# A change to a kernel

A Trainium2 kernel in Tile for eight cores. Each change is traced through the code before it is run; then its result is given, and at the end why.

## The inputs

From the reference program:

~~~python
kernel_name = 'mk_decoder_preln_d1_seqx_r8_f1b4e3'
~~~

The reference program's inputs, by name, type and shape, before any split over the cores:

~~~text
x: bfloat16 [32, 128, 128]
ctx_1024: bfloat16 [32, 128, 128]
L0_attn_Wq: bfloat16 [128, 128]
L0_attn_bq: bfloat16 [128]
L0_attn_Wk: bfloat16 [128, 128]
L0_attn_bk: bfloat16 [128]
L0_attn_Wv: bfloat16 [128, 128]
L0_attn_bv: bfloat16 [128]
L0_attn_Wo: bfloat16 [128, 128]
L0_attn_bo: bfloat16 [128]
L0_xattn_Wq: bfloat16 [128, 128]
L0_xattn_bq: bfloat16 [128]
L0_xattn_Wk: bfloat16 [128, 128]
L0_xattn_bk: bfloat16 [128]
L0_xattn_Wv: bfloat16 [128, 128]
L0_xattn_bv: bfloat16 [128]
L0_ffn_centroids: bfloat16 [8, 128]
L0_ffn_w1: bfloat16 [8, 128, 512]
L0_ffn_b1: bfloat16 [8, 512]
L0_ffn_w2: bfloat16 [8, 512, 128]
L0_ffn_b2: bfloat16 [8, 128]
L0_ffn_gamma: bfloat16 [8, 128]
L0_ffn_beta: bfloat16 [8, 128]
~~~

## The kernel

This version passes the check below. Parts that the changes do not touch are left out, as marked.

~~~python
from concourse import bass, mybir
F32 = mybir.dt.float32
F16 = mybir.dt.float16
BF = mybir.dt.bfloat16
AF = mybir.ActivationFunctionType
ALU = mybir.AluOpType
AX = mybir.AxisListType
EPS = 1e-5
B = 4
E = 8
CAP = 128
def input_shard_spec():
    s = (("core_a", "core_b", "hbm"), None, None)
    return {"x": s, "ctx_1024": s}
def run_interleaved(gens):
    t = 0
    live = list(gens)
    while live:
        nxt = []
        for s, g in live:
            if s <= t:
                try:
                    next(g)
                except StopIteration:
                    continue
            nxt.append((s, g))
        live = nxt
        t += 1
def kernel(tc, ins, outs):
    nc = tc.nc
    out = outs[0]
    with (
        tc.sbuf_pool(name="const", bufs=1) as cp,
        tc.sbuf_pool(name="work", bufs=4) as wp,
        tc.psum_pool(name="ps", bufs=1) as pp,
    ):
        def big():
# ... lines 38 to 55 stand in the diff
            t = cp.tile(shape, dt, name=name)
            eng.dma_start(out=t[:], in_=src)
            return t
        nc.scalar.preload_act_table_set("natural_log_exp_and_others")
        x = ld(nc.sync, "x", ins["x"].rearrange("b s d -> s b d"), [128, B, 128])
        wq = ld(nc.sync, "wq", ins["L0_attn_Wq"][:, :], [128, 128])
        wk = ld(nc.sync, "wk", ins["L0_attn_Wk"][:, :], [128, 128])
        bq = ld(nc.scalar, "bq", col("L0_attn_bq"), [128, 1])
        wo = ld(nc.sync, "wo", ins["L0_attn_Wo"][:, :], [128, 128])
        wv = ld(nc.sync, "wv", ins["L0_attn_Wv"][:, :], [128, 128])
        bv = ld(nc.scalar, "bv", col("L0_attn_bv"), [128, 1])
        bob = ld(nc.scalar, "bob", row("L0_attn_bo").broadcast_to([128, 128]), [128, 128])
        ctx = ld(nc.sync, "ctx", ins["ctx_1024"].rearrange("b s d -> s b d"), [128, B, 128])
        xwk = ld(nc.sync, "xwk", ins["L0_xattn_Wk"][:, :], [128, 128])
        xwv = ld(nc.sync, "xwv", ins["L0_xattn_Wv"][:, :], [128, 128])
        xwq = ld(nc.sync, "xwq", ins["L0_xattn_Wq"][:, :], [128, 128])
        w1 = ld(nc.sync, "w1", ins["L0_ffn_w1"].rearrange("e d f -> d e f"), [128, E, 512])
        w2 = ld(nc.sync, "w2", ins["L0_ffn_w2"].rearrange("e (p c) d -> p e c d", c=4), [128, E, 4, 128])
        ident = cp.tile([128, 128], BF, name="ident")
        nc.vector.memset(ident[:], 0.0)
        nc.gpsimd.affine_select(out=ident[:], in_=ident[:], compare_op=ALU.not_equal, fill=1.0, base=0,
                                pattern=[[-1, 128]], channel_multiplier=1)
        ones = cp.tile([128, 128], BF, name="ones")
# ... lines 79 to 85 stand in the diff
        nc.gpsimd.affine_select(out=hm4[:], in_=hm4[:], compare_op=ALU.is_ge, fill=0.0, base=0,
                                pattern=[[-8, 4], [-32, 4]], channel_multiplier=1)
        nc.gpsimd.affine_select(out=hm4[:], in_=hm4[:], compare_op=ALU.is_ge, fill=0.0, base=7,
                                pattern=[[8, 4], [32, 4]], channel_multiplier=-1)
        identf = cp.tile([128, 128], F32, name="identf")
        nc.vector.tensor_copy(identf[:], ident[:])
        lt = cp.tile([128, 128], BF, name="lt")
        nc.gpsimd.affine_select(out=lt[:], in_=ones[:], compare_op=ALU.is_gt, fill=0.0, base=0,
                                pattern=[[1, 128]], channel_multiplier=-1)
        xbk = ld(nc.gpsimd, "xbk", col("L0_xattn_bk"), [128, 1])
        xbq = ld(nc.gpsimd, "xbq", col("L0_xattn_bq"), [128, 1])
        xbvb = ld(nc.gpsimd, "xbvb", row("L0_xattn_bv").broadcast_to([128, 128]), [128, 128])
# ... lines 98 to 106 left out
        iota = cp.tile([128, E * CAP], F16, name="iota")
        nc.gpsimd.iota(iota[:], pattern=[[1, E * CAP]], base=1, channel_multiplier=0,
                       allow_small_or_imprecise_dtypes=True)
        iotap = cp.tile([128, E], F32, name="iotap")
        nc.gpsimd.iota(iotap[:], pattern=[[CAP, E]], base=1, channel_multiplier=1,
# ... lines 112 to 115 left out
        nc.gpsimd.iota(crz[0:1, 1, :], pattern=[[CAP, E]], base=0, channel_multiplier=0,
                       allow_small_or_imprecise_dtypes=True)
        va = cp.tile([128, B, 16, 9], BF, name="va")
        nc.vector.memset(va[:], 1.0)
        sel = cp.tile([128, E, 128], BF, name="sel")
        nc.vector.tensor_scalar(out=sel[:], in0=ident[:, 0:8].unsqueeze(2).broadcast_to([128, E, 128]),
                                scalar1=1.0 / 128, scalar2=None, op0=ALU.mult)
        hm1 = cp.tile([128, 4], F32, name="hm1")
        nc.vector.tensor_reduce(out=hm1[:], in_=hm4[:], axis=AX.X, op=ALU.add)
        A = cp.tile([128, 128], BF, name="A")
        ac = cp.tile([128, 1], F32, name="ac")
        Bv = cp.tile([128, 128], BF, name="Bv")
        cvo = cp.tile([128, 128], F32, name="cvo")
# ... lines 129 to 162 stand in the diff
        yT = cp.tile([128, B, 128], BF, name="yT")
        vo = cp.tile([128, B, 128], BF, name="vo")
        x1 = cp.tile([128, B, 128], F32, name="x1")
        SC = 1.0 / (128.0 ** 0.5)
        SX = 1.0 / (8.0 ** 0.5)
# ... lines 168 to 226 stand in the diff
        w3 = cp.tile([128, 3, 128], BF, name="w3")
        KT = cp.tile([128, B, 128], BF, name="KT")
        ctxT = cp.tile([128, B, 128], BF, name="ctxT")
        def prep_ctx():
            p = big()[:, 0:256].bitcast(BF).rearrange("p (k d) -> p k d", k=4)
            for k, t in enumerate((xwk, xwv, xwq)):
                nc.tensor.transpose(p[:, k, :], t[:], ident[:])
            nc.scalar.copy(w3[:], p[:, 0:3, :])
            nc.gpsimd.tensor_copy(xbf[:, 0:1], xbk[:])
            nc.gpsimd.tensor_copy(xbf[:, 1:2], xbq[:])
            yield
            p = big()[:, 0:256].bitcast(BF).rearrange("p (k d) -> p k d", k=4)
            for b in range(B):
                nc.tensor.transpose(p[:, b, :], ctx[:, b, :], ident[:])
            nc.scalar.copy(ctxT[:], p[:])
            yield
            p = big()
            nc.tensor.matmul(p[:], w3[:, 0, :], ctxT[:], start=True, stop=True)
            nc.scalar.activation(KT[:].rearrange("p b k -> p (b k)"), p[:], AF.Identity, bias=xbf[:, 0:1])
            p = big()[:].rearrange("p (b d) -> p b d", b=B)
            for b in range(B):
                nc.tensor.matmul(p[:, b, :], ctxT[:, b, :], w3[:, 1, :], start=True, stop=True)
            yield
            for c in range(4):
                nc.gpsimd.tensor_scalar(out=KTm[:, c, :, :], in0=KT[:], scalar1=hm1[:, c:c + 1], scalar2=0.0,
                                        op0=ALU.mult, op1=ALU.add)
            for b in range(B):
                nc.vector.tensor_tensor(out=va[:, b, :, 0:8], in0=p[:, b, :].rearrange("p (h i) -> p h i", i=8),
                                        in1=xbvb[:].rearrange("p (h i) -> p h i", i=8), op=ALU.add)
                yield
        w1p = cp.tile([128, E, 4, 128], BF, name="w1p")
        cpT = cp.tile([128, E], F32, name="cpT")
        def prep_ffn():
            cm = cp.tile([8, 2], F32, name="cm")
            cst = cp.tile([8, 6], F32, name="cst")
            nc.vector.bn_stats(out=cst[:], in_=cent[:])
            nc.vector.bn_aggr(out=cm[:], in_=cst[:])
# ... lines 264 to 270 stand in the diff
            nc.gpsimd.tensor_tensor(out=gb[:, 1, :], in0=bet[:], in1=gam[:], op=ALU.subtract)
            for k in range(2):
                nc.tensor.transpose(p[:, 8 + 8 * k:16 + 8 * k], gb[:, k, :], identf[:8, :8])
            nc.vector.tensor_copy(cpT[:], p[:, 0:8])
            gT = cp.tile([128, 2, 8], F32, name="gT")
            nc.vector.tensor_copy(gT[:, 0, :], p[:, 8:16])
            nc.vector.tensor_scalar(out=gT[:, 1, :], in0=p[:, 16:24], scalar1=1.0 / 128, scalar2=None, op0=ALU.mult)
            nc.gpsimd.tensor_scalar(out=b2z[:], in0=b2z[:], scalar1=128.0, scalar2=0.0, op0=ALU.mult, op1=ALU.add)
            yield
            for e in range(E):
                p = big()
                M = wp.tile([128, 128], BF, name="M")
                nc.gpsimd.tensor_scalar(out=M[:], in0=ident[:], scalar1=gT[:, 0, e:e + 1],
                                        scalar2=gT[:, 1, e:e + 1], op0=ALU.mult, op1=ALU.add)
                nc.tensor.matmul(p[:], M[:], w1[:, e, :], start=True, stop=False)
                nc.tensor.matmul(p[:], sel[:, e, :], b1z[:], start=False, stop=True)
                (nc.scalar.copy if e % 2 == 0 else nc.vector.tensor_copy)(
                    w1p[:, e, :, :].rearrange("p c f -> p f c"), p[:].rearrange("p (f c) -> p f c", c=4))
                yield
# ... lines 290 to 299 stand in the diff
        rzx = cp.tile([128, B, 16], F32, name="rzx")
        st = {}
        def exps(b, qb, ee):
            for j in range(4):
                p = big()
                for c in range(4):
                    nc.tensor.matmul(p[:, 128 * c:128 * c + 128], KTm[32 * j:32 * j + 32, c, b, :],
                                     qb[32 * j:32 * j + 32, :], start=True, stop=True, tile_position=(32 * j, 0))
                nc.scalar.activation(ee[:, 4 * j:4 * j + 4, :], p[:].rearrange("p (c q) -> p c q", q=128), AF.Exp,
                                     scale=SX)
        def exps_safe(b, qb, ee):
            for j in range(4):
                p = big()
                nc.tensor.matmul(p[:], qb[32 * j:32 * j + 32, :], KTm[32 * j:32 * j + 32, :, b, :], start=True,
                                 stop=True, tile_position=(32 * j, 0))
                nm = wp.tile([128, 4], F32, name="nm")
                nc.vector.tensor_reduce(out=nm[:], in_=p[:].rearrange("p (c k) -> p c k", k=128), axis=AX.X,
                                        op=ALU.max)
                nc.vector.tensor_scalar(out=nm[:], in0=nm[:], scalar1=-SX, scalar2=None, op0=ALU.mult)
                pn = wp.tile([128, 4, 128], BF, name="pn")
                for c in range(4):
                    nc.scalar.activation(pn[:, c, :], p[:, 128 * c:128 * c + 128], AF.Exp, bias=nm[:, c:c + 1],
                                         scale=SX)
                t = big()[:, 0:256].bitcast(BF).rearrange("p (c q) -> p c q", c=4)
# ... lines 324 to 405 stand in the diff
        Gov = cp.tile([128, B, NO * CAP], BF, name="Gov")
        pvb = cp.tile([128, B, 128], F16, name="pvb")
        ov = cp.tile([128, 4, 8], F32, name="ov")
        zer = cp.tile([128, 8], F32, name="zer")
        nc.vector.memset(zer[:], 0.0)
        eov = cp.tile([128, 4], F32, name="eov")
        eoi = cp.tile([128, 4], mybir.dt.int32, name="eoi")
        oho = cp.tile([128, B, 8], F32, name="oho")
        pvv = cp.tile([128, B, 8], F32, name="pvv")
        pov = cp.tile([128, B], F32, name="pov")
        GT = cp.tile([128, NB, B * 128], BF, name="GT")
        xsT = cp.tile([128, NB, CAP], BF, name="xsT")
        ys = cp.tile([128, NB, 128], BF, name="ys")
        mine = cp.tile([128, B, 128], BF, name="mine")
        def new_rk():
            rk = acc()[:, 0:16 * (B + 1)].rearrange("p (b t e) -> p b t e", t=2, e=8)
            nc.tensor.matmul(rk, ones[:], crz[:].unsqueeze(1).broadcast_to([128, B + 1, 2, 8]), start=True, stop=True,
                             skip_group_check=True)
            st["rk"] = rk
        def overflow():
            tot = st["rk"][:, B, 0, :]
            nc.vector.tensor_scalar(out=ov[:, 0, :], in0=tot, scalar1=128.5, scalar2=None, op0=ALU.is_gt)
            nc.vector.scalar_tensor_tensor(out=ov[:, 0, :], in0=tot, scalar=256.5, in1=ov[:, 0, :], op0=ALU.is_gt,
                                           op1=ALU.add)
            nc.vector.scalar_tensor_tensor(out=ov[:, 0, :], in0=tot, scalar=384.5, in1=ov[:, 0, :], op0=ALU.is_gt,
                                           op1=ALU.add)
            nc.vector.tensor_tensor_scan(out=ov[:, 1, :], data0=ov[:, 0, :], data1=zer[:], initial=0.0, op0=ALU.add,
                                         op1=ALU.add)
            nc.vector.scalar_tensor_tensor(out=ov[:, 2, :], in0=ov[:, 0, :], scalar=-1.0, in1=ov[:, 1, :],
                                           op0=ALU.mult, op1=ALU.add)
            yield
# ... lines 437 to 443 stand in the diff
                nc.vector.tensor_scalar(out=ov[:, 3, :], in0=ov[:, 1, :], scalar1=o + 0.5, scalar2=0.0, op0=ALU.is_lt,
                                        op1=ALU.add, accum_out=eov[:, o:o + 1])
            nc.vector.tensor_scalar(out=eoi[:, 0:NO], in0=eov[:, 0:NO], scalar1=float(E - 1), scalar2=None,
                                    op0=ALU.min)
            yield
            st["eregs"] = [nc.values_load(eoi[0:1, o:o + 1], engines=[mybir.EngineType.PE], min_val=0, max_val=E - 1,
                                          skip_runtime_bounds_check_because="clamped to E - 1 just above")
                           for o in range(NO)]
            nc.vector.tensor_reduce(out=pov[:], in_=pvv[:], axis=AX.X, op=ALU.add)
            yield
            p = big()
            for b in range(B):
                nc.vector.tensor_scalar(out=Gov[:, b, :], in0=iota[:, 0:NO * CAP], scalar1=pov[:, b:b + 1],
                                        scalar2=None, op0=ALU.is_equal)
                nc.tensor.transpose(p[:, 128 * b:128 * b + 128], pov[:, b:b + 1].broadcast_to([128, 128]), identf[:])
            nc.scalar.copy(pvb[:].rearrange("p b t -> p (b t)"), p[:])
            yield
            g = big()
            for b in range(B):
                nc.tensor.matmul(g[:, 0:NO * CAP], xh1[:, b, :], Gov[:, b, :], start=(b == 0), stop=(b == B - 1))
            nc.scalar.copy(xsT[:, E:NB, :], g[:, 0:NO * CAP].rearrange("p (e s) -> p e s", e=NO))
            yield
        def gather():
            for half in range(2):
                g = big()
                for b in range(B):
                    nc.tensor.matmul(g[:], xh1[:, b, :], G[:, b, 512 * half:512 * half + 512], start=(b == 0),
                                     stop=(b == B - 1))
                nc.scalar.copy(xsT[:, 4 * half:4 * half + 2, :].rearrange("p e s -> p (e s)"), g[:, 0:256])
                nc.vector.tensor_copy(xsT[:, 4 * half + 2:4 * half + 4, :].rearrange("p e s -> p (e s)"),
                                      g[:, 256:512])
                yield
        def expert(k):
# ... lines 477 to 479 left out
                SL = sel[:, k, :]
            else:
                r = st["eregs"][k - E]
                W1 = lambda c: w1p[:, bass.ds(r, 1), c, :]
                W2 = lambda c: w2[:, bass.ds(r, 1), c, :]
                SL = sel[:, bass.ds(r, 1), :]
            h = big()
            for c in range(4):
                nc.tensor.matmul(h[:, 128 * c:128 * c + 128], W1(c), xsT[:, k, :], start=True, stop=True)
# ... lines 489 to 495 stand in the diff
            pb = posbc if k < E else pvb
            nc.vector.tensor_scalar(out=GT[:, k, :], in0=pb[:].rearrange("p b t -> p (b t)"),
                                    scalar1=iotap[:, k % E:k % E + 1], scalar2=None, op0=ALU.is_equal)
            nc.vector.tensor_copy(ys[:, k, :], p[:, 0:128])
            yield
            y = st["y"]
            for b in range(B):
                nc.tensor.matmul(y[:, b, :], GT[:, k, 128 * b:128 * b + 128], ys[:, k, :],
                                 start=(k == 0 and b == 0), stop=(k == NB - 1), skip_group_check=True)
            yield
        def experts():
            st["y"] = acc()[:].rearrange("p (b d) -> p b d", b=B)
            run_interleaved([(k, expert(k)) for k in range(NB)])
            y = st["y"]
            for b in range(B):
                nc.vector.scalar_tensor_tensor(out=mine[:, b, :], in0=y[:, b, :], scalar=alpha[:, b:b + 1],
                                               in1=sf[:, b, :], op0=ALU.mult, op1=ALU.add)
        good = cp.tile([128, 2, B * 16], F32, name="good")
        goodb = cp.tile([128, B * 16], BF, name="goodb")
        flag = cp.tile([128, 1], F32, name="flag")
        flagi = cp.tile([128, 1], mybir.dt.int32, name="flagi")
        LO, HI = 1e-25, 1e25
        def guard():
            z = rzx[:].rearrange("p b h -> p (b h)")
# ... lines 520 to 550 stand in the diff
            cc.remote_dma_broadcast_einops(every[:], mine[:].rearrange("p b d -> p (b d)"), remote_sem=recv,
                                           repeat="R p f -> S p R f")
            cc.wait_inc(recv, 16, acquire=[every[:]])
        nc.sync.dma_start(out=out.rearrange("(r b) s d -> s r b d", r=8),
                          in_=every[:].rearrange("p r (b d) -> p r b d", b=B))
~~~

## The check

Each version is built for the chip and then run in the instruction-level simulator with its race detector on. The run must end, and the outputs must be finite and agree with the reference within bounds. A version can fail by a data race, a semaphore race, a deadlock, NaN or inf, wrong values, a read of memory that it has not written, or a refusal by the build. The simulator fills memory that was never written with NaN and refuses most reads of bytes that still belong to an earlier tile. Tile gives a tile its slot at its first write; tiles of one tag take their slots in the order in which the code first writes them, while other ready work may be reordered; a deadlock over slots is found when the kernel is built.

## Change 1, to the kernel above

~~~diff
--- before.py
+++ after.py
@@ -38,18 +38,11 @@
             return pp.tile([128, 512], F32, name="big", bufs=4)
         def acc():
             return pp.tile([128, 512], F32, name="acc", bufs=1)
-        bank = [pp.tile([128, 512], F32, name=f"bank{i}", bufs=1) for i in range(3)]
-        turn = {}
-        def ring(key, slots):
-            k = turn.get(key, 0)
-            turn[key] = k + 1
-            return slots[k % len(slots)]
-        sp = lambda: ring("sp", [bank[0][:, 128 * i:128 * i + 128] for i in range(4)])
-        sm = lambda: ring("sm", [bank[1][:, 128 * i:128 * i + 128] for i in range(4)])
-        smb = lambda: sm()[:, 0:64].bitcast(BF)
-        po = lambda: ring("po", [bank[2][:, 144 * i:144 * i + 144] for i in range(3)])
-        aff = lambda: ring("aff", [bank[2][:, 432 + 24 * i:456 + 24 * i] for i in range(3)])
-        l2 = lambda: ring("l2", bank)
+        def sm():
+            return pp.tile([128, 512], F32, name="sm", bufs=3)
+        def pair(p, dt=F32):
+            p = p[:, 0:256] if dt is F32 else p[:, 0:128].bitcast(dt)
+            return p.rearrange("p (k d) -> p k d", k=2)
         col = lambda n: ins[n].rearrange("(p o) -> p o", o=1)
         row = lambda n: ins[n].rearrange("(o p) -> o p", o=1)
         def ld(eng, name, src, shape, dt=BF):
@@ -79,7 +72,7 @@
         nc.vector.memset(ones[:], 1.0)
         eps = cp.tile([128, 1], F32, name="eps")
         nc.vector.memset(eps[:], EPS)
-        mhalf = cp.tile([128, 1], F32, name="mhalf")
+        mhalf = cp.tile([128, 2], F32, name="mhalf")
         nc.vector.memset(mhalf[:], -0.5)
         hm4 = cp.tile([128, 4, 4], BF, name="hm4")
         nc.vector.memset(hm4[:], 1.0)
@@ -129,34 +122,33 @@
         xb = cp.tile([128, B, 128], F32, name="xb")
         woT = cp.tile([128, 128], BF, name="woT")
         def prep_self():
-            p = po()
+            p = sm()
             nc.tensor.matmul(p[:, 0:128], wq[:], wk[:], start=True, stop=True)
             nc.tensor.matmul(p[:, 128:129], wk[:], bq[:], start=True, stop=True)
             nc.scalar.copy(A[:], p[:, 0:128])
-            nc.vector.tensor_copy(ac[:], p[:, 128:129])
-            yield
-            p = smb()
-            nc.tensor.transpose(p[:], wo[:], ident[:])
-            nc.scalar.copy(woT[:], p[:])
+            nc.scalar.copy(ac[:], p[:, 128:129])
+            yield
+            p = sm()[:, 0:64].bitcast(BF)
+            nc.tensor.transpose(p, wo[:], ident[:])
+            nc.scalar.copy(woT[:], p)
             yield
             p = sm()
-            nc.tensor.matmul(p[:], wv[:], woT[:], start=True, stop=True)
-            nc.scalar.copy(Bv[:], p[:])
-            yield
-            p = sm()
-            nc.tensor.matmul(p[:], bv[:].broadcast_to([128, 128]), woT[:], start=True, stop=True)
-            nc.vector.tensor_tensor(out=cvo[:], in0=p[:], in1=bob[:], op=ALU.add)
+            nc.tensor.matmul(p[:, 0:128], wv[:], woT[:], start=True, stop=True)
+            nc.tensor.matmul(p[:, 128:256], bv[:].broadcast_to([128, 128]), woT[:], start=True, stop=True)
+            nc.vector.tensor_copy(Bv[:], p[:, 0:128])
+            nc.vector.tensor_tensor(out=cvo[:], in0=p[:, 128:256], in1=bob[:], op=ALU.add)
             yield
             for b in range(B):
                 nc.gpsimd.tensor_tensor(out=xb[:, b, :], in0=x[:, b, :], in1=cvo[:], op=ALU.add)
                 yield
         def stats(src, tag):
-            st = wp.tile([128, 6], F32, name="bst" + tag)
-            nc.vector.bn_stats(out=st[:], in_=src)
-            mv = wp.tile([128, 2], F32, name="bmv" + tag)
-            nc.vector.bn_aggr(out=mv[:], in_=st[:])
-            r = wp.tile([128, 1], F32, name="rs" + tag)
-            nc.scalar.activation(r[:], mv[:, 1:2], AF.Ln, bias=eps[:])
+            mv = wp.tile([128, 2, 2], F32, name="bmv" + tag)
+            for i in range(2):
+                st = wp.tile([128, 6], F32, name="bst" + tag)
+                nc.vector.bn_stats(out=st[:], in_=src[:, i, :])
+                nc.vector.bn_aggr(out=mv[:, i, :], in_=st[:])
+            r = wp.tile([128, 2], F32, name="rs" + tag)
+            nc.scalar.activation(r[:], mv[:, :, 1], AF.Ln, bias=eps[:])
             nc.scalar.activation(r[:], r[:], AF.Exp, scale=-0.5)
             return mv, r
         xnT = cp.tile([128, B, 128], BF, name="xnT")
@@ -168,59 +160,74 @@
         def layernorm_T(src, tag):
             mv, r = stats(src, tag)
             yield
-            xn = wp.tile([128, 128], BF, name="xn" + tag)
-            nc.vector.tensor_scalar(out=xn[:], in0=src, scalar1=mv[:, 0:1], scalar2=r[:], op0=ALU.subtract,
-                                    op1=ALU.mult)
-            yield
-            p = smb()
-            nc.tensor.transpose(p[:], xn[:], ident[:])
+            xn = wp.tile([128, 2, 128], BF, name="xn" + tag)
+            for i in range(2):
+                nc.vector.tensor_scalar(out=xn[:, i, :], in0=src[:, i, :], scalar1=mv[:, i, 0:1],
+                                        scalar2=r[:, i:i + 1], op0=ALU.subtract, op1=ALU.mult)
+            yield
+            p = pair(sm(), BF)
+            for i in range(2):
+                nc.tensor.transpose(p[:, i, :], xn[:, i, :], ident[:])
             return p
-        def self_attn(b):
-            p = yield from layernorm_T(x[:, b, :], "a")
-            nc.scalar.copy(xnT[:, b, :], p[:])
-            yield
-            p = sm()
-            nc.tensor.matmul(p[:], A[:], xnT[:, b, :], start=True, stop=True)
-            nc.scalar.activation(yT[:, b, :], p[:], AF.Identity, bias=ac[:])
-            yield
-            s = sp()
-            nc.tensor.matmul(s[:], yT[:, b, :], xnT[:, b, :], start=True, stop=True)
-            p = sm()
-            nc.tensor.matmul(p[:], xnT[:, b, :], Bv[:], start=True, stop=True)
-            yield
-            m8 = wp.tile([128, 4, 8], F32, name="m8")
-            sw = wp.tile([128, 128], F32, name="sw")
-            nc.vector.max(out=m8[:, 0, :], in_=s[:])
-            nmx = wp.tile([128, 1], F32, name="nmx")
-            nc.gpsimd.tensor_scalar(out=nmx[:], in0=m8[:, 0, 0:1], scalar1=-SC, scalar2=None, op0=ALU.mult)
-            nc.scalar.copy(vo[:, b, :], p[:])
-            yield
+        def self_attn(g):
+            bs = slice(2 * g, 2 * g + 2)
+            p = yield from layernorm_T(x[:, bs, :], "a")
+            nc.scalar.copy(xnT[:, bs, :], p)
+            yield
+            p = pair(sm())
+            nc.tensor.matmul(p, A[:], xnT[:, bs, :], start=True, stop=True)
+            nc.scalar.activation(yT[:, bs, :], p, AF.Identity, bias=ac[:])
+            yield
+            p = pair(sm())
+            for i in range(2):
+                nc.tensor.matmul(p[:, i, :], yT[:, 2 * g + i, :], xnT[:, 2 * g + i, :], start=True, stop=True)
+            s = wp.tile([128, 2, 128], F32, name="s")
+            nc.scalar.copy(s[:], p)
+            yield
+            p = pair(sm())
+            for i in range(2):
+                nc.tensor.matmul(p[:, i, :], xnT[:, 2 * g + i, :], Bv[:], start=True, stop=True)
+            m8 = wp.tile([128, 2, 4, 8], F32, name="m8")
+            sw = wp.tile([128, 2, 128], F32, name="sw")
+            nmx = wp.tile([128, 2], F32, name="nmx")
+            for i in range(2):
+                nc.vector.max(out=m8[:, i, 0, :], in_=s[:, i, :])
+            nc.gpsimd.tensor_scalar(out=nmx[:], in0=m8[:, :, 0, 0], scalar1=-SC, scalar2=None, op0=ALU.mult)
+            nc.scalar.copy(vo[:, bs, :], p)
+            yield
+            ex = wp.tile([128, 2, 128], F32, name="ex")
             src = s
-            ex = wp.tile([128, 128], F32, name="ex")
             for k in range(3):
-                nc.vector.match_replace(out=sw[:], in_to_replace=m8[:, k, :], in_values=src[:], imm_value=-3.0e38)
-                if k == 0:
-                    nc.scalar.activation(ex[:], s[:], AF.Exp, bias=nmx[:], scale=SC)
-                yield
-                nc.vector.max(out=m8[:, k + 1, :], in_=sw[:])
+                for i in range(2):
+                    nc.vector.match_replace(out=sw[:, i, :], in_to_replace=m8[:, i, k, :], in_values=src[:, i, :],
+                                            imm_value=-3.0e38)
+                    if k == 0:
+                        nc.scalar.activation(ex[:, i, :], s[:, i, :], AF.Exp, bias=nmx[:, i:i + 1], scale=SC)
+                yield
+                for i in range(2):
+                    nc.vector.max(out=m8[:, i, k + 1, :], in_=sw[:, i, :])
                 src = sw
                 yield
-            pt = wp.tile([128, 128], BF, name="pt")
-            z = wp.tile([128, 1], F32, name="z")
-            nc.vector.scalar_tensor_tensor(out=pt[:], in0=s[:], scalar=m8[:, 3, 7:8], in1=ex[:], op0=ALU.is_ge,
-                                           op1=ALU.mult, accum_out=z[:])
-            rz = wp.tile([128, 1], F32, name="rz")
-            yield
+            pt = wp.tile([128, 2, 128], BF, name="pt")
+            z = wp.tile([128, 2], F32, name="z")
+            for i in range(2):
+                nc.vector.scalar_tensor_tensor(out=pt[:, i, :], in0=s[:, i, :], scalar=m8[:, i, 3, 7:8],
+                                               in1=ex[:, i, :], op0=ALU.is_ge, op1=ALU.mult, accum_out=z[:, i:i + 1])
+            rz = wp.tile([128, 2], F32, name="rz")
             nc.vector.reciprocal(rz[:], z[:])
-            p = smb()
-            nc.tensor.transpose(p[:], pt[:], ident[:])
-            ptT = wp.tile([128, 128], BF, name="ptT")
-            nc.scalar.copy(ptT[:], p[:])
-            yield
-            o = sm()
-            nc.tensor.matmul(o[:], ptT[:], vo[:, b, :], start=True, stop=True)
-            nc.vector.scalar_tensor_tensor(out=x1[:, b, :], in0=o[:], scalar=rz[:], in1=xb[:, b, :], op0=ALU.mult,
-                                           op1=ALU.add)
+            yield
+            p = pair(sm(), BF)
+            for i in range(2):
+                nc.tensor.transpose(p[:, i, :], pt[:, i, :], ident[:])
+            ptT = wp.tile([128, 2, 128], BF, name="ptT")
+            nc.scalar.copy(ptT[:], p)
+            yield
+            p = pair(sm())
+            for i in range(2):
+                nc.tensor.matmul(p[:, i, :], ptT[:, i, :], vo[:, 2 * g + i, :], start=True, stop=True)
+            for i in range(2):
+                nc.vector.scalar_tensor_tensor(out=x1[:, 2 * g + i, :], in0=p[:, i, :], scalar=rz[:, i:i + 1],
+                                               in1=xb[:, 2 * g + i, :], op0=ALU.mult, op1=ALU.add)
             yield
         xbf = cp.tile([128, 2], F32, name="xbf")
         KTm = cp.tile([128, 4, B, 128], BF, name="KTm")
@@ -264,7 +271,7 @@
             cc = cp.tile([8, 128], F32, name="cc")
             nc.vector.tensor_scalar(out=cc[:], in0=cent[:], scalar1=cm[:, 0:1], scalar2=None, op0=ALU.subtract)
             yield
-            p = aff()
+            p = sm()
             nc.tensor.transpose(p[:, 0:8], cc[:], identf[:8, :8])
             gb = cp.tile([8, 2, 128], F32, name="gb")
             nc.gpsimd.tensor_copy(gb[:, 0, :], gam[:])
@@ -290,10 +297,10 @@
         x2 = cp.tile([128, B, 128], F32, name="x2")
         sf = cp.tile([128, B, 128], F32, name="sf")
         alpha = cp.tile([128, B], F32, name="alpha")
-        amax = cp.tile([128, B, 8], F32, name="amax")
+        amax = cp.tile([128, B], F32, name="amax")
         oneh = cp.tile([128, B, 2, 8], BF, name="oneh")
         ohm = cp.tile([128, B, 8], BF, name="ohm")
-        rank = cp.tile([128, B, 8], F32, name="rank")
+        rank = cp.tile([128, B, 2, 8], F32, name="rank")
         xh1 = cp.tile([128, B, 128], BF, name="xh1")
         G = cp.tile([128, B, E * CAP], BF, name="G")
         posbc = cp.tile([128, B, 128], F16, name="posbc")
@@ -324,82 +331,96 @@
                 for c in range(4):
                     nc.tensor.transpose(t[:, c, :], pn[:, c, :], ident[:])
                 nc.scalar.copy(ee[:, 4 * j:4 * j + 4, :], t)
-        def xattn(b, safe=False):
-            p = yield from layernorm_T(x1[:, b, :], "b")
-            xT = wp.tile([128, 128], BF, name="xT")
-            nc.scalar.copy(xT[:], p[:])
-            yield
-            p = sm()
-            nc.tensor.matmul(p[:], w3[:, 2, :], xT[:], start=True, stop=True)
-            qb = wp.tile([128, 128], BF, name="qb")
-            nc.scalar.activation(qb[:], p[:], AF.Identity, bias=xbf[:, 1:2])
-            yield
-            ee = wp.tile([128, 16, 128], BF, name="ee")
-            (exps_safe if safe else exps)(b, qb, ee)
-            yield
-            o = po()[:, 0:144].rearrange("p (h i) -> p h i", i=9)
-            for h in range(16):
-                nc.tensor.matmul(o[:, h, :], ee[:, h, :], va[:, b, h, :], start=True, stop=True)
-            nc.vector.reciprocal(rzx[:, b, :], o[:, :, 8])
-            yield
-            ox = wp.tile([128, 16, 8], F32, name="ox")
-            nc.vector.tensor_tensor(out=ox[:], in0=o[:, :, 0:8],
-                                    in1=rzx[:, b, :].unsqueeze(2).broadcast_to([128, 16, 8]), op=ALU.mult)
-            yield
-            nc.vector.tensor_tensor(out=x2[:, b, :], in0=ox[:].rearrange("p h i -> p (h i)"), in1=x1[:, b, :],
-                                    op=ALU.add)
-            yield
-            p = sm()
-            nc.tensor.transpose(p[:], x2[:, b, :], identf[:])
-            x2T = wp.tile([128, 128], F32, name="x2T")
-            nc.scalar.copy(x2T[:], p[:])
-            mv, r1 = stats(x2[:, b, :], "c")
-            yield
-            t3 = wp.tile([128, 6], F32, name="t3")
-            nc.gpsimd.tensor_scalar(out=t3[:, 0:1], in0=mv[:, 1:2], scalar1=1.0 + EPS, scalar2=EPS * EPS, op0=ALU.mult,
-                                    op1=ALU.add)
-            nc.gpsimd.tensor_tensor(out=t3[:, 0:1], in0=t3[:, 0:1], in1=mhalf[:], op=ALU.pow)
-            nc.gpsimd.tensor_scalar(out=t3[:, 1:2], in0=mv[:, 0:1], scalar1=-1.0, scalar2=None, op0=ALU.mult)
-            nc.gpsimd.tensor_scalar(out=t3[:, 2:3], in0=t3[:, 1:2], scalar1=t3[:, 0:1], scalar2=1.0, op0=ALU.mult,
-                                    op1=ALU.add)
-            nc.gpsimd.tensor_scalar(out=xh1[:, b, :], in0=x2[:, b, :], scalar1=t3[:, 0:1], scalar2=t3[:, 2:3],
-                                    op0=ALU.mult, op1=ALU.add)
-            p = aff()
-            nc.tensor.matmul(p[:, 0:8], x2T[:], cpT[:], start=True, stop=True)
-            nc.vector.max(out=amax[:, b, :], in_=p[:, 0:8])
-            yield
-            nc.vector.tensor_scalar(out=oneh[:, b, :, :], in0=p[:, 0:8].unsqueeze(1).broadcast_to([128, 2, 8]),
-                                    scalar1=amax[:, b, 0:1], scalar2=None, op0=ALU.is_ge)
+        def xattn(g, safe=False):
+            bs = slice(2 * g, 2 * g + 2)
+            p = yield from layernorm_T(x1[:, bs, :], "b")
+            xT = wp.tile([128, 2, 128], BF, name="xT")
+            nc.scalar.copy(xT[:], p)
+            yield
+            p = pair(sm())
+            nc.tensor.matmul(p, w3[:, 2, :], xT[:], start=True, stop=True)
+            qb = wp.tile([128, 2, 128], BF, name="qb")
+            nc.scalar.activation(qb[:], p, AF.Identity, bias=xbf[:, 1:2])
+            yield
+            ees = []
+            for i in range(2):
+                ee = wp.tile([128, 16, 128], BF, name="ee")
+                (exps_safe if safe else exps)(2 * g + i, qb[:, i, :], ee)
+                ees.append(ee)
+                yield
+            o = sm()[:, 0:288].rearrange("p (b h i) -> p b h i", b=2, i=9)
+            for i in range(2):
+                for h in range(16):
+                    nc.tensor.matmul(o[:, i, h, :], ees[i][:, h, :], va[:, 2 * g + i, h, :], start=True, stop=True)
+            nc.vector.reciprocal(rzx[:, bs, :], o[:, :, :, 8])
+            ox = wp.tile([128, 2, 16, 8], F32, name="ox")
+            for i in range(2):
+                nc.vector.tensor_tensor(out=ox[:, i, :, :], in0=o[:, i, :, 0:8],
+                                        in1=rzx[:, 2 * g + i, :].unsqueeze(2).broadcast_to([128, 16, 8]), op=ALU.mult)
+            yield
+            for i in range(2):
+                nc.vector.tensor_tensor(out=x2[:, 2 * g + i, :], in0=ox[:, i, :, :].rearrange("p h i -> p (h i)"),
+                                        in1=x1[:, 2 * g + i, :], op=ALU.add)
+            yield
+            p = pair(sm())
+            for i in range(2):
+                nc.tensor.transpose(p[:, i, :], x2[:, 2 * g + i, :], identf[:])
+            x2T = wp.tile([128, 2, 128], F32, name="x2T")
+            nc.scalar.copy(x2T[:], p)
+            mv, r1 = stats(x2[:, bs, :], "c")
+            yield
+            t3 = wp.tile([128, 6, 2], F32, name="t3")
+            gp = lambda o, i0, s1, s2=None, o0=ALU.mult, o1=ALU.add: nc.gpsimd.tensor_scalar(
+                out=o, in0=i0, scalar1=s1, scalar2=s2, op0=o0, **({} if s2 is None else {"op1": o1}))
+            gt = lambda o, i0, i1, op=ALU.mult: nc.gpsimd.tensor_tensor(out=o, in0=i0, in1=i1, op=op)
+            gp(t3[:, 0, :], mv[:, :, 1], 1.0 + EPS, EPS * EPS)
+            gt(t3[:, 0, :], t3[:, 0, :], mhalf[:], ALU.pow)
+            gp(t3[:, 1, :], mv[:, :, 0], -1.0)
+            gt(t3[:, 2, :], t3[:, 1, :], t3[:, 0, :])
+            gp(t3[:, 2, :], t3[:, 2, :], 1.0, o0=ALU.add)
+            for i in range(2):
+                gp(xh1[:, 2 * g + i, :], x2[:, 2 * g + i, :], t3[:, 0, i:i + 1], t3[:, 2, i:i + 1])
+            p = sm()[:, 0:16].rearrange("p (b e) -> p b e", b=2)
+            for i in range(2):
+                nc.tensor.matmul(p[:, i, :], x2T[:, i, :], cpT[:], start=True, stop=True)
+            nc.vector.tensor_reduce(out=amax[:, bs], in_=p, axis=AX.X, op=ALU.max)
+            for i in range(2):
+                nc.vector.tensor_scalar(out=oneh[:, 2 * g + i, :, :],
+                                        in0=p[:, i, :].unsqueeze(1).broadcast_to([128, 2, 8]),
+                                        scalar1=amax[:, 2 * g + i:2 * g + i + 1], scalar2=None, op0=ALU.is_ge)
             yield
             rk = st["rk"]
-            nc.tensor.matmul(rk[:, b, :, :], lt[:], oneh[:, b, :, :], start=False, stop=True, skip_group_check=True)
-            nc.tensor.matmul(rk[:, b + 1:B + 1, :, :], ones[:],
-                             oneh[:, b, :, :].unsqueeze(1).broadcast_to([128, B - b, 2, 8]), start=False, stop=True,
-                             skip_group_check=True)
-            pos = wp.tile([128, 1], F32, name="pos")
-            junk = wp.tile([128, 8], F32, name="junk")
-            nc.vector.scalar_tensor_tensor(out=ohm[:, b, :], in0=rk[:, b, 0, :], scalar=float(CAP),
-                                           in1=oneh[:, b, 0, :], op0=ALU.is_lt, op1=ALU.mult)
-            nc.vector.scalar_tensor_tensor(out=junk[:], in0=rk[:, b, 1, :], scalar=0.0, in1=ohm[:, b, :], op0=ALU.add,
-                                           op1=ALU.mult, accum_out=pos[:])
-            nc.scalar.copy(rank[:, b, :], rk[:, b, 0, :])
-            yield
-            nc.vector.tensor_scalar(out=G[:, b, :], in0=iota[:], scalar1=pos[:], scalar2=None, op0=ALU.is_equal)
-            p = sm()
-            nc.tensor.transpose(p[:], pos[:].broadcast_to([128, 128]), identf[:])
-            nc.scalar.copy(posbc[:, b, :], p[:])
-            yield
-            nc.gpsimd.tensor_scalar(out=t3[:, 3:4], in0=r1[:], scalar1=1.0, scalar2=None, op0=ALU.add)
-            nc.gpsimd.tensor_scalar(out=t3[:, 4:5], in0=t3[:, 1:2], scalar1=r1[:], scalar2=None, op0=ALU.mult)
-            nc.gpsimd.tensor_scalar(out=sf[:, b, :], in0=x2[:, b, :], scalar1=t3[:, 3:4], scalar2=t3[:, 4:5],
-                                    op0=ALU.mult, op1=ALU.add)
-            nc.gpsimd.tensor_scalar(out=t3[:, 5:6], in0=amax[:, b, 0:1], scalar1=r1[:], scalar2=-1.0, op0=ALU.mult,
-                                    op1=ALU.mult)
-            en = wp.tile([128, 1], F32, name="en")
-            nc.scalar.activation(en[:], t3[:, 5:6], AF.Exp)
-            yield
-            nc.gpsimd.tensor_scalar(out=en[:], in0=en[:], scalar1=1.0, scalar2=None, op0=ALU.add)
-            nc.vector.reciprocal(alpha[:, b:b + 1], en[:])
+            for b in range(2 * g, 2 * g + 2):
+                nc.tensor.matmul(rk[:, b, :, :], lt[:], oneh[:, b, :, :], start=False, stop=True,
+                                 skip_group_check=True)
+                nc.tensor.matmul(rk[:, b + 1:B + 1, :, :], ones[:],
+                                 oneh[:, b, :, :].unsqueeze(1).broadcast_to([128, B - b, 2, 8]), start=False,
+                                 stop=True, skip_group_check=True)
+            pos = wp.tile([128, 2], F32, name="pos")
+            junk = wp.tile([128, 2, 8], F32, name="junk")
+            nc.vector.scalar_tensor_tensor(out=ohm[:, bs, :], in0=rk[:, bs, 0, :], scalar=float(CAP),
+                                           in1=oneh[:, bs, 0, :], op0=ALU.is_lt, op1=ALU.mult)
+            nc.vector.tensor_copy(rank[:, bs, :], rk[:, bs, :, :])
+            nc.vector.tensor_tensor(out=junk[:], in0=rank[:, bs, 1, :], in1=ohm[:, bs, :], op=ALU.mult)
+            nc.vector.tensor_reduce(out=pos[:], in_=junk[:], axis=AX.X, op=ALU.add)
+            yield
+            p = pair(sm())
+            for i in range(2):
+                nc.vector.tensor_scalar(out=G[:, 2 * g + i, :], in0=iota[:], scalar1=pos[:, i:i + 1], scalar2=None,
+                                        op0=ALU.is_equal)
+                nc.tensor.transpose(p[:, i, :], pos[:, i:i + 1].broadcast_to([128, 128]), identf[:])
+            nc.scalar.copy(posbc[:, bs, :], p)
+            yield
+            gp(t3[:, 3, :], r1[:], 1.0, o0=ALU.add)
+            gt(t3[:, 4, :], t3[:, 1, :], r1[:])
+            for i in range(2):
+                gp(sf[:, 2 * g + i, :], x2[:, 2 * g + i, :], t3[:, 3, i:i + 1], t3[:, 4, i:i + 1])
+            gt(t3[:, 5, :], amax[:, bs], r1[:])
+            en = wp.tile([128, 2], F32, name="en")
+            nc.scalar.activation(en[:], t3[:, 5, :], AF.Exp, scale=-1.0)
+            yield
+            gp(en[:], en[:], 1.0, o0=ALU.add)
+            nc.vector.reciprocal(alpha[:, bs], en[:])
             yield
         NO = 3
         NB = E + NO
@@ -437,7 +458,7 @@
             nc.gpsimd.tensor_scalar(out=ov[:, 2, :], in0=ov[:, 2, :], scalar1=128.0, scalar2=-127.0, op0=ALU.mult,
                                     op1=ALU.add)
             nc.gpsimd.tensor_tensor(out=oho[:], in0=oneh[:, :, 0, :], in1=ohm[:], op=ALU.subtract)
-            nc.gpsimd.tensor_tensor(out=pvv[:], in0=rank[:], in1=ov[:, 2, :].unsqueeze(1).broadcast_to([128, B, 8]),
+            nc.gpsimd.tensor_tensor(out=pvv[:], in0=rank[:, :, 0, :], in1=ov[:, 2, :].unsqueeze(1).broadcast_to([128, B, 8]),
                                     op=ALU.add)
             nc.gpsimd.tensor_tensor(out=pvv[:], in0=pvv[:], in1=oho[:], op=ALU.mult)
             for o in range(NO):
@@ -489,7 +510,7 @@
             hT = wp.tile([128, 4, CAP], BF, name="hT")
             nc.scalar.activation(hT[:].rearrange("p c s -> p (c s)"), h[:], AF.Relu)
             yield
-            p = l2()
+            p = sm()
             for c in range(4):
                 nc.tensor.matmul(p[:, 0:128], hT[:, c, :], W2(c), start=(c == 0), stop=False)
             nc.tensor.matmul(p[:, 0:128], SL, b2z[:], start=False, stop=True)
@@ -520,31 +541,26 @@
             nc.gpsimd.tensor_scalar(out=good[:, 0, :], in0=z, scalar1=LO, scalar2=None, op0=ALU.is_ge)
             nc.gpsimd.tensor_scalar(out=good[:, 1, :], in0=z, scalar1=HI, scalar2=None, op0=ALU.is_le)
             nc.gpsimd.tensor_tensor(out=goodb[:], in0=good[:, 0, :], in1=good[:, 1, :], op=ALU.mult)
-            p = l2()
+            p = sm()
             nc.tensor.matmul(p[:, 0:B * 16], ones[:], goodb[:], start=True, stop=True)
             nc.vector.tensor_reduce(out=flag[:], in_=p[:, 0:B * 16], axis=AX.X, op=ALU.add)
             nc.vector.tensor_copy(flagi[:], flag[:])
-        if True:
-            gens = [(0, prep_self())]
-            gens += [(0, self_attn(0)), (0, self_attn(1)), (1, self_attn(2)), (1, self_attn(3))]
-            gens += [(6, prep_ctx()), (13, prep_ffn())]
-            gens += [(17 + 3 * b, xattn(b)) for b in range(B)]
+        new_rk()
+        def chain(g):
+            yield from self_attn(g)
+            yield from xattn(g)
+        run_interleaved([(0, prep_self()), (0, chain(0)), (3, chain(1)), (4, prep_ctx()), (9, prep_ffn())])
+        run_interleaved([(0, gather()), (0, overflow())])
+        guard()
+        experts()
+        fr = nc.values_load(flagi[0:1, 0:1], min_val=0, max_val=1 << 20,
+                            skip_runtime_bounds_check_because="only compared with a constant")
+        with tc.If(fr < 128 * B * 16):
             new_rk()
-            run_interleaved(gens)
-        if True:
+            for g in range(2):
+                run_interleaved([(0, xattn(g, safe=True))])
             run_interleaved([(0, gather()), (0, overflow())])
-            guard()
             experts()
-        fr = nc.values_load(flagi[0:1, 0:1], min_val=0, max_val=1 << 20,
-                            skip_runtime_bounds_check_because="only compared with 0")
-        with tc.If(fr < 128 * B * 16):
-            if True:
-                new_rk()
-                for b in range(B):
-                    run_interleaved([(0, xattn(b, safe=True))])
-            if True:
-                run_interleaved([(0, gather()), (0, overflow())])
-                experts()
         every = cp.tile([128, 8, B * 128], BF, name="every")
         with tc.collective(replica_groups=[list(range(8))], shared_outs=[every[:]], sems=1) as cc:
             (recv,) = cc.sems
~~~

### Trace

1. The hunks, in order.
 - PSUM: three hand-rotated `bank{i}` tiles go. Tag `sm` with `bufs=3` and helper `pair` come in.
 - `mhalf` becomes [128, 2].
 - `prep_self` uses `sm()`, with Bv and cvo sharing one tile.
 - `stats`, `layernorm_T` and `self_attn` take two batches per generator.
 - `prep_ffn` replaces `aff()` by `sm()`.
 - `amax` becomes [128, B] and `rank` [128, B, 2, 8].
 - `xattn(g)` works on pairs.
 - `overflow` reads `rank[:, :, 0, :]`.
 - `expert` and `guard` use `sm()` for `l2()`.
 - The driver runs `chain(0)` at tick 0, `chain(1)` at 3, `prep_ctx` at 4, `prep_ffn` at 9, and rebuilds the fallback.

2. PSUM space. `big` takes 4 banks, `acc` 1, `sm` 3, so 8 of 8. Each tile is 512 fp32, 2 KiB, one bank. The old count was also 4+1+3.

3. Can `sm` deadlock with three slots? A deadlock on this tag would need the last access to some tile n-3 to come after the first write of tile n in code order. `layernorm_T` returns `p` straight after the transposes, and the caller's `nc.scalar.copy(xnT[:, bs, :], p)` follows with no yield. The score tile is copied to SBUF `s` in the same step. `vo`, `ptT`, `x1`, `o`, `x2T`, the logits, `posbc`, `prep_self` and `prep_ffn` all finish with their tile before the next `yield`. In `expert`, the tile goes from matmuls to `nc.vector.tensor_copy(ys[:, k, :], p[:, 0:128])` before its yield. No `sm` tile lives across a yield, so each slot's release depends only on earlier code.

4. The other tags. `prep_ctx` holds one `big` tile from tick 6 to 10. `prep_ffn` first takes `big` at 11 and `exps` at 19, and one long holder out of four would not exhaust the slots anyway. `ee` is taken twice per chain: four tiles for four slots. The fallback's fifth and sixth come after the first pair's readers. `s`, `sw`, `ex`, `t3`, `rsc` have one long-lived tile per chain. `acc`: rk's last reads are in `overflow`, before `experts` writes y, and y's reads into `mine` precede the second `new_rk`.

5. Is anything read before it is written in code order, now that the ticks moved?
 - `prep_self` is first in the list: A, ac at tick 0, woT at 1, Bv, cvo at 2, xb at 3 to 6.
 - chain(0): stats 0, xn 1, xnT 2, yT 3, s 4, vo 5, the k loop 6 to 11, pt 12, ptT 13, x1 14. A, Bv and xb are all earlier.
 - `prep_ctx`: w3 and xbf at 4, ctxT 5, KT 6, KTm 7, va 7 to 10. chain(0) reads w3 at 18, KTm at 19, va at 21.
 - `prep_ffn`: cpT at 10, w1p at 11 to 18. The logits come after 21, the experts after the whole loop.
 
 chain(1) is three ticks later everywhere.

6. Shapes in `pair`. F32: 256 columns to [128, 2, 128]. BF: 128 fp32 words bitcast to 256 bf16. Each transpose writes 128 contiguous bf16 starting at byte 0 or 256. The Trainium skill's PSUM page says a 2-byte transpose writes whole 4-byte words; even unit-step runs starting on a word land correctly. The second transpose clearing bank bits does no harm because nothing accumulates there. Likewise in `prep_self`, columns 128:129 and 128:256 are independent single matmuls.

7. `o` takes 2×16×9 = 288 columns, 1152 bytes, inside one bank. Each matmul is start and stop alone. `rzx[:, bs, :]` and `o[:, :, :, 8]` are both [128, 2, 16]. `exps` gets `qb[:, i, :]`, a [128, 128] view that it slices by 32 partitions; its four row tiles each write their own `big` tile, since `p = big()` is inside the j loop.

8. Top-32 selection. k=0 reads `s`, writes `sw`; k=1, 2 work in place on `sw`; after k=2 `m8[:, i, 3, :]` is written. `m8[:, i, 3, 7:8]` is the 32nd largest. `ex` is written for both i at k=0 with `nmx[:, i:i + 1]`, and nmx covers both columns through `m8[:, :, 0, 0]`. z has both columns before the reciprocal.

9. Do the two chains disturb the rank accumulation? `new_rk()` runs first with `start=True` over 80 columns, setting all bits there. chain(0) adds b=0 into blocks 0 and 1:5, b=1 into 1 and 2:5, then reads blocks 0 and 1, complete by then. chain(1), three ticks later in code, adds b=2 to 2 and 3:5, b=3 to 3 and 4:5, and reads 2 and 3. No start flag recurs in that bank. PE writes against VectorE reads of that tile are ordered by the framework's same-bank dependency tracking. Block 4 is read only in `overflow`.

10. Algebra of the router. Old pos was the sum of rk1·ohm; now `rank` copies both halves, junk is rank[…,1,:]·ohm and an add reduce gives pos: equal. The overflow code takes half 0, as before. The old `t3[2]` was (-mean)·rstd+1; the new one multiplies then adds 1. The old exponent carried -1 in t3[5]; now `scale=-1.0` does. sf uses r1+1 and -mean·r1, unchanged. The reduce max over 8 logits equals the old first entry of the 8-max.

11. Engines. Every new GpSimd operand (m8, mv, t3, mhalf, amax, r1, en, x2 and rank among them) is in SBUF; the Trainium skill's PSUM page bars PSUM from that engine. VectorE instructions have one PSUM input at most: x1 takes p with xb, ohm takes rk with oneh, junk takes rank with ohm. The `mhalf` widening matches the [128, 2] pow operands.

12. SBUF grows by about 17 KiB: s 4, sw, ex, ox and x2T 2 each, six bf16 work tiles 1 each. The visible large constants and work tiles sum to well under 150 KiB, short of the roughly 208 KiB the Trainium skill's SBUF page gives as usable.

13. Leftover names. The printed code no longer uses `sp`, `smb`, `po`, `aff` or `l2`. The left-out lines are marked as untouched and sit in constant loading and the head of `expert`. `st` inside `stats` is local, so the dictionary in `xattn` is intact.

14. Fallback. Inside the If, `new_rk` precedes both `xattn(g, safe=True)` runs, and g=0 ends before g=1, so block order holds. `gather`, `overflow` and `experts` rewrite `xsT`, `GT`, `ys` and `mine` in full.

15. Weighing. No fault was met on any traced path. The riskiest new access is the shared rk bank, added to by two staggered chains; the three-tick lag and the single `start=True` in `new_rk` close it. The next is the three-slot `sm` tag, closed by no tile spanning a yield. The forecast is that the version passes.

Verdict before the run: it passes the check (chance of passing: 87 in 100).

### Result

The version passed the check.

## Why change 1 passed

A near version read memory that it had not written, or went out of bounds:

~~~text
concourse.bass_interp.WorkerFailure: Worker process crashed during simulation: 1 (exit code 1), 2 (exit code 1), 4 (exit code 1), 5 (exit code 1), 6 (exit code 1), 7 (exit code 1), 8 (exit code 1)
Worker 1 raised RuntimeError: Attempt to read data for sbuf tensor x1_192 (id: 50) accessed memory that's uninitialized
(The other workers' errors are in this exception's `raised`, and on stderr.)
~~~

From that version to this one:

~~~diff
--- before.py
+++ after.py
@@ -547,7 +547,8 @@
             nc.vector.tensor_copy(flagi[:], flag[:])
         new_rk()
-        gens = [(0, prep_self()), (0, self_attn(0)), (1, self_attn(1)), (4, prep_ctx()), (9, prep_ffn())]
-        gens += [(13, xattn(0)), (16, xattn(1))]
-        run_interleaved(gens)
+        def chain(g):
+            yield from self_attn(g)
+            yield from xattn(g)
+        run_interleaved([(0, prep_self()), (0, chain(0)), (3, chain(1)), (4, prep_ctx()), (9, prep_ffn())])
         run_interleaved([(0, gather()), (0, overflow())])
         guard()
~~~

Tile takes its order from the code, so a tile must be written earlier in trace order than it is read. That rule comes from the code and the message. The place most easily broken is the hand-over of `x1` from `self_attn` to `xattn`.

`self_attn(0)`, started at tick 0, resumes in turn for statistics 0, `xn` 1, `xnT` 2, `yT` 3, `s` 4, `vo` 5, the k loop 6 to 11, `pt` 12, `ptT` 13, and writes `x1` at 14. In this version `yield from xattn(g)` follows `yield from self_attn(g)` in one generator, so the `stats` call inside `layernorm_T(x1[:, bs, :], "b")` falls at tick 15 and cannot be traced before the write, whatever the tick counts.

The near version started `xattn(0)` by hand at 13, one tick before that write. Its message names `x1_192` as uninitialized, which is that read. Its second pair, `self_attn(1)` from 1, writes `x1` at 15, and `xattn(1)` starts at 16, so by count it was in order; the first pair's statistics are the only read of `x1` traced before its write.

Other cross-generator inputs also arrive early: `w3` at 4, `KTm` at 7, `va` by 10, against reads at 18, 19 and 21.

The trace in hindsight. The forecast was right. Step 5 decided it: it counted `x1` at tick 14 and placed the chained `xattn` after it, though it did not single out this hand-over as the tightest.

Step 12 is false twice. "grows by about 17 KiB": its own items, 4 + 4×2 + 6×1, make 18 KiB. "sum to well under 150 KiB": the printed tiles come to about 155 KiB, still far below 208.

Step 13 rested partly on left-out lines. The pass settles, for the build and the simulator, the slot order of `sm`, the shared rank bank and the space total; the chip was not run.

To carry over. When separately started generators are regrouped or given new start ticks, count the yields of the producer up to its last write and compare with the consumer's first read, or check that one `yield from` follows the other.
